# A change to a kernel

A Trainium2 kernel in raw Bass. Each change is traced through the code before it is run; then its result is given, and at the end why.

## The inputs

From the reference program:

~~~python
kernel_name = 'mk_adaln_d1_jaxref_r4_f4c4b8'
_drawn_inputs = setup_inputs
def setup_inputs(seed: int=0):
    np.random.seed(seed)
    _w = jnp.asarray
    def _L0_attn_setup():
        import jax, jax.numpy as jnp
        import numpy as np
        B, N, D_IN, D_OUT, H = (2, 512, 256, 256, 16)
        HEAD_DIM = D_OUT // H
        key = jax.random.key(seed)
        ks = jax.random.split(key, 8)
        s = 0.02
        return {'x': jax.random.normal(ks[0], (B, N, D_IN), dtype=jnp.float32), 'Wq': jax.random.normal(ks[1], (D_IN, D_OUT), dtype=jnp.float32) * s, 'Wk': jax.random.normal(ks[2], (D_IN, D_OUT), dtype=jnp.float32) * s, 'Wv': jax.random.normal(ks[3], (D_IN, D_OUT), dtype=jnp.float32) * s, 'Wo': jax.random.normal(ks[4], (D_OUT, D_OUT), dtype=jnp.float32) * s, 'bo': jnp.zeros((D_OUT,), dtype=jnp.float32), 'w': jax.random.uniform(ks[5], (H,), dtype=jnp.float32), 'v': jax.random.uniform(ks[6], (H,), dtype=jnp.float32)}
    _L0_attn_in = _L0_attn_setup()
    def _L0_ffn_setup():
        import jax, jax.numpy as jnp
        import numpy as np
        B, S, D = (4, 1024, 256)
        DD = 4 * D
        N_EXPERTS = 8
        CAPACITY = 1.0
        LN_EPS = 1e-05
        key = jax.random.key(seed)
        ks = jax.random.split(key, 8)
        s1 = 1.0 / np.sqrt(D)
        s2 = 1.0 / np.sqrt(DD)
        return {'x': jax.random.normal(ks[0], (B, S, D), jnp.float32), 'gate_w': jax.random.normal(ks[1], (N_EXPERTS, D), jnp.float32) * 0.02, 'ln_w': jnp.ones((D,), jnp.float32), 'ln_b': jnp.zeros((D,), jnp.float32), 'fc1s': jax.random.normal(ks[2], (N_EXPERTS, DD, D), jnp.float32) * s1, 'b1s': jax.random.normal(ks[3], (N_EXPERTS, DD), jnp.float32) * s1, 'fc2s': jax.random.normal(ks[4], (N_EXPERTS, D, DD), jnp.float32) * s2, 'b2s': jax.random.normal(ks[5], (N_EXPERTS, D), jnp.float32) * s2}
    _L0_ffn_in = _L0_ffn_setup()
    _L0_c = _w((lambda *s: np.random.randn(*s).astype(np.float32) * 0.05)(2, 256))
    _L0_wmod = _w((lambda *s: np.random.randn(*s).astype(np.float32) * 0.05)(256, 6 * 256) * 256 ** (-0.5))
    _d = {'L0_attn_x': _L0_attn_in['x'], 'L0_attn_Wq': _L0_attn_in['Wq'], 'L0_attn_Wk': _L0_attn_in['Wk'], 'L0_attn_Wv': _L0_attn_in['Wv'], 'L0_attn_Wo': _L0_attn_in['Wo'], 'L0_attn_bo': _L0_attn_in['bo'], 'L0_attn_w': _L0_attn_in['w'], 'L0_attn_v': _L0_attn_in['v'], 'L0_ffn_gate_w': _L0_ffn_in['gate_w'], 'L0_ffn_ln_w': _L0_ffn_in['ln_w'], 'L0_ffn_ln_b': _L0_ffn_in['ln_b'], 'L0_ffn_fc1s': _L0_ffn_in['fc1s'], 'L0_ffn_b1s': _L0_ffn_in['b1s'], 'L0_ffn_fc2s': _L0_ffn_in['fc2s'], 'L0_ffn_b2s': _L0_ffn_in['b2s'], 'L0_c': _L0_c, 'L0_wmod': _L0_wmod}
    _x0 = _d['L0_attn_x']
    _d['L0_attn_x'] = jax.random.normal(jax.random.fold_in(jax.random.key(seed), 1), (2, 2048, 256), dtype=_x0.dtype)
    del _x0
    return _d
def setup_inputs(seed=0):
    import zlib
    import numpy as np
    out = dict(_drawn_inputs(seed))
    spreads = {'L0_attn_bo': (0.0, 0.322), 'L0_ffn_ln_w': (1.0, 0.6), 'L0_ffn_ln_b': (0.0, 2.0)}
    factors = {'L0_attn_Wq': 8.0,
     'L0_attn_Wk': 8.0,
     'L0_attn_Wv': 8.0,
     'L0_attn_Wo': 8.0,
     'L0_attn_w': 8.0,
     'L0_attn_v': 8.0,
     'L0_ffn_b1s': 49.429,
     'L0_ffn_b2s': 64.0}
    for name, (base, spread) in spreads.items():
        noise = np.random.default_rng([zlib.crc32(name.encode()), seed]).standard_normal(out[name].shape)
        drawn = base * np.exp(spread * noise) if base else spread * noise
        out[name] = jnp.asarray(drawn.astype(out[name].dtype))
    for name, factor in factors.items():
        out[name] = (out[name] * factor).astype(out[name].dtype)
    return out
~~~

## The kernel

This version passes the check below. Parts that the changes do not touch are left out, as marked.

~~~python
from contextlib import ExitStack
import concourse.bass as bass
from concourse import mybir
F32 = mybir.dt.float32
BF16 = mybir.dt.bfloat16
I32 = mybir.dt.int32
U32 = mybir.dt.uint32
ALU = mybir.AluOpType
ACT = mybir.ActivationFunctionType
AX = mybir.AxisListType
P = 128
B, N, D = 2, 2048, 256
H = 16
HD = D // H
TOK = B * N
NT = TOK // P
BT = N // P
KC = D // P
E = 8
F = 4 * D
FC = F // P
CAP = TOK // E
# ... lines 23 to 25 left out
LN_GROUP = 4
NG = NT // LN_GROUP
GW = LN_GROUP * P
# ... lines 29 to 31 left out
VW = 32
# ... lines 33 to 35 left out
def adaln_block(nc, x, c_t, wmod, wq, wk, wv, wo, bo, dist_w, dist_v, gate_t, ln_w, ln_b,
                fc1_t, b1, fc2_t, b2, consts, out):
    ctx = ExitStack()
    with ctx:
        def sb(name, shape, dt=F32):
            return ctx.enter_context(nc.sbuf_tensor(name, shape, dt))
        def ps(name, shape, dt=F32):
            return ctx.enter_context(nc.psum_tensor(name, shape, dt))
        def dram(name, shape, dt):
            return nc.dram_tensor(name, shape, dt, kind="Internal").ap()
        q_split = dram("q_split", (3, D, TOK), BF16)
# ... lines 47 to 52 stand in the diff
        region_c = sb("region_c", [P, NT * D])
        region_s = sb("region_s", [P, 4096])
        region_t = sb("region_t", [P, 4096])
        region_o = sb("region_o", [P, 4096])
# ... lines 57 to 63 stand in the diff
        mask_full = bconst[:, C_FULL:C_FULL + P]
        same_expert = bconst[:, C_SAME:C_SAME + P]
        rows_before = bconst[:, C_BELOW:C_BELOW + P]
        tile_of = bconst[:, C_TILE:C_TILE + NT * E]
# ... lines 68 to 75 left out
        b1_sb = sb("b1_sb", [P, E, FC])
        moments = sb("moments", [P, NT, 2])
        rstd = sb("rstd", [P, NT])
        stacks = region_s[:, :].bitcast(BF16).rearrange("p (b w t) -> p b w t", b=B, w=2)
# ... lines 80 to 85 stand in the diff
                src = q_split[s, bass.ds(h * HD, HD), t0:t0 + N]
                src = bass.AP(tensor=src.tensor, offset=src.offset, ap=[[0, copies], *src.ap])
                sp.dma_start(stacks[first * HD:(first + copies) * HD, b, 0, :], src).then_inc(loaded[b], 16)
            for first, count in ((0, 3), (3, 3), (6, 2)):
                src = k_split[0:count, bass.ds(h * HD, HD), t0:t0 + N]
                sp.dma_start(stacks[first * HD:(first + count) * HD, b, 1, :], src).then_inc(loaded[b], 16)
            src = factor_rows[bass.ds(h, 1), 0:N]
            sp.dma_start(factors[:, b, :], bass.AP(tensor=src.tensor, offset=src.offset, ap=[[1, P], [1, N]])).then_inc(loaded[b], 16)
        with ExitStack() as st, nc.Block() as block:
            sem = lambda name: st.enter_context(nc.semaphore(name))
            ld_x = [sem(f"ld_x{i}") for i in range(4)]
# ... lines 97 to 107 left out
            PB, SPLITS = 3, 4
            psum_xt = st.enter_context(nc.psum_tensor("psum_xt", [P, KC, GW], F32))
            psum_proj = st.enter_context(nc.psum_tensor("psum_proj", [P, PB, GW], F32))
# ... lines 111 to 129 left out
            stats = st.enter_context(nc.sbuf_tensor("stats", [P, NT, 6], F32))
            gtmp = region_p[:, 1536:2048].rearrange("p (i d) -> p i d", i=2)
            XQ = NT // 4
            N_REST = 6
            @block.sync
            def _(sp):
# ... lines 136 to 143 left out
                for u in range(4 * NG):
# ... lines 145 to 155 left out
                    dst = (q_split, k_split)[which]
# ... lines 157 to 161 left out
            def _(pool):
# ... lines 163 to 206 left out
                def deviation(i):
                    act.wait_ge(var_done, i + 1)
                    nc.scalar.activation(rstd[:, i * XQ:(i + 1) * XQ], rstd[:, i * XQ:(i + 1) * XQ],
                                         ACT.Sqrt).then_inc(sqrt_done, 1)
# ... lines 211 to 245 left out
            def _(dve):
# ... lines 247 to 307 left out
                def gate_rows(n):
# ... lines 309 to 318 left out
                    dst = gates[:, b, 2, :] if i else attn_gate[:, b, :]
# ... lines 320 to 352 left out
            def _(pe):
# ... lines 354 to 384 left out
                for g in range(NG):
# ... lines 386 to 406 left out
                    if 1 <= g < 1 + 2 * B:
                        mod_rows(g - 1)
        attention(nc, locals())
# ... lines 410 to 416 stand in the diff
    ROUNDS = 17
    GROUPS = 2 * B
    NR = ROUNDS * GROUPS
    BATCHES = (4, 4, 4, 5)
    NBT = GROUPS * len(BATCHES)
# ... lines 422 to 428 stand in the diff
    for region, counts in packing:
        starts = [sum(counts[:m]) * P for m in range(len(counts))]
        rows.update({nb - 1: region[:, at:at + nb * P] for nb, at in zip(counts, starts)})
    sums = region_o[:, 3584:4096].rearrange("p (i w t) -> p i w t", i=2, w=2)
    weight_slots = [region_p[:, i * SW:(i + 1) * SW] for i in range(4)] + [region_o[:, i * SW:(i + 1) * SW] for i in range(5)]
    firsts = ((12, 13, 14, 15), (8, 9, 10, 11))
    seconds = ((3, 2, 1, 0), (7, 6, 5, 4))
# ... lines 436 to 450 left out
    NS = len(slots)
    slots_of = [[s for s in range(NS) if slots[s][0] == n] for n in range(NTL)]
    first_of = [min(s for s in range(NS) if tiles[slots[s][0]][0] == b) for b in range(B)]
    last_of = [max(s for s in range(NS) if tiles[slots[s][0]][0] == b) for b in range(B)]
    before = [sum(hi - lo for _, lo, hi in slots[:s]) for s in range(NS)]
    due = [at / STREAMS - LEAD for at in before]
    ready = [max(due[s] + (slots[s][2] - slots[s][1]) / STREAMS for s in slots_of[n]) for n in range(NTL)]
    def block_of(r, j):
        long, short = firsts[r // ROUNDS % 2][j], seconds[r // ROUNDS % 2][j]
# ... lines 460 to 465 left out
    for g in range(GROUPS):
        for m, size in enumerate(BATCHES):
            batch_of += [g * len(BATCHES) + m] * size
            batch_end.append(len(batch_of) - 1)
# ... lines 470 to 492 stand in the diff
    events += [(ready[n] + 1.0, "negate", n) for n in pools]
    events += [(ready[n] + 1.01, "prelu", n) for n in prelus]
    events += [(ready[n] + 1.3, "pshift", n) for n in pools]
    events += [(ready[n] + (2.4 if n in pools else 1.2), "mask", n) for n in range(NTL)]
    events.sort()
    order_of_all = sorted((t + h * NR, what, j, h) for h in range(H) for t, what, j in events)
    mask_order = [n for _, what, n in events if what == "mask"]
    masked_to = [mask_order.index(n) + 1 for n in range(NTL)]
    for kind in ("shift", "relu", "negate", "prelu", "pshift"):
# ... lines 502 to 508 left out
    with ExitStack() as st, nc.Block() as block:
        sem = lambda name: st.enter_context(nc.semaphore(name))
        score_done, scaled = sem("score_done"), sem("scaled")
# ... lines 512 to 557 stand in the diff
                    b, t = tiles[n]
                    if j == first_of[b]:
                        pe.wait_ge(loaded[b], h * LOADS + LOADS)
                    pe.wait_ge(scaled, h * NS + (FREE_SCALED + j - SB + 1))
                    nc.tensor.matmul(score_ps[:, j % SB, 0:(hi - lo) * P], stacks[:, b, 0, t * P:(t + 1) * P],
                                     stacks[:, b, 1, lo * P:hi * P], start=True, stop=True).then_inc(score_done, 1)
                elif what == "turn":
# ... lines 565 to 576 stand in the diff
                    g = j // len(BATCHES)
                    b = g // 2
                    if j % len(BATCHES) == 0:
                        pe.wait_ge(pv_saved, h * GROUPS + (FREE_SAVED + g))
                        if g % 2 == 0:
                            pe.wait_ge(values_done[b], h + 1)
                    pe.wait_ge(exp_done, h * NR + (FREE_EXP + batch_end[j] + 1))
                    for r in range(NR):
                        if batch_of[r] == j:
                            for q in range(STREAMS):
                                t, k, short = block_of(r, q)
# ... lines 588 to 599 stand in the diff
            act.sem_inc(exp_done, FREE_EXP)
            act.sem_inc(pv_saved, FREE_SAVED)
            def emit(what, j, h):
                if what == "values":
                    act.wait_ge(pv_done, h * NBT + (FREE_PV - NBT + NBT // B * (j + 1)))
                    nc.scalar.copy(vblock[:, j, :, 0:HD], vals[:, j * BT:(j + 1) * BT, bass.ds(h * HD, HD)]).then_inc(values_done[j], 1)
                elif what == "turn":
# ... lines 607 to 613 stand in the diff
                    lo, hi = m * nb // 2, (m + 1) * nb // 2
                    act.wait_ge(scaled, h * NS + (FREE_SCALED + max(s for s in slots_of[n] if slots[s][1] < hi) + 1))
                    row = rows[tiles[n][1]][:, lo * P:hi * P]
# ... lines 617 to 629 stand in the diff
                    b, t = tiles[n]
                    if j == first_of[b]:
# ... lines 632 to 639 left out
                    nc.vector.tensor_tensor_reduce(out=rows[t][:, lo * P:hi * P], in0=score_ps[:, j % SB, 0:(hi - lo) * P],
                                                   in1=factors[:, b, u0:u0 + (hi - lo) * P], scale=1.0,
                                                   scalar=maxima[:, place - 1, n:n + 1] if place else 0.0, op0=ALU.mult, op1=ALU.max,
                                                   accum_out=maxima[:, place, n:n + 1]).then_inc(scaled, 1)
                elif what == "shift":
# ... lines 645 to 666 stand in the diff
                if what == "negate":
                    wait_top(pool, n, h)
                    nc.gpsimd.tensor_scalar(maxima[:, 4, n:n + 1], top(n), -1.0, 0.0, ALU.mult, ALU.add).then_inc(negated, 1)
                elif what == "prelu":
                    row = rows[tiles[n][1]]
                    nc.gpsimd.tensor_scalar(row, row, LARGEST, 0.0, ALU.min, ALU.max).then_inc(relu_pool, 1)
                elif what == "pshift":
                    if n in prelus:
                        pool.wait_ge(relu_pool, h * len(prelus) + (prelus.index(n) + 1))
                    else:
                        pool.wait_ge(relu_act, h * (2 * len(relus)) + 2 * (relus.index(n) + 1))
                    pool.wait_ge(negated, h * len(pools) + (pools.index(n) + 1))
                    row = rows[tiles[n][1]]
                    nc.gpsimd.tensor_scalar(row, row, maxima[:, 4, n:n + 1], 1.0, ALU.add, ALU.mult).then_inc(shifted_pool, 1)
                elif what == "mask":
                    if n in dshifts:
                        pool.wait_ge(shifted, h * len(dshifts) + (dshifts.index(n) + 1))
                    else:
                        pool.wait_ge(shifted_pool, h * len(pools) + (pools.index(n) + 1))
                    t = tiles[n][1]
                    diagonal = rows[t][:, t * P:(t + 1) * P]
                    nc.gpsimd.affine_select(out=diagonal, in_=diagonal, pattern=[[-1, P]], compare_op=ALU.is_ge, fill=MASKED,
                                            base=P - 1, channel_multiplier=-1).then_inc(masked, 1)
            over_heads(emit)
def mixture(nc, o):
    g_ = lambda *names: [o[k] for k in names]
    x, out, normed, fc1_t, fc2_t, b2 = g_("x", "out", "normed", "fc1_t", "fc2_t", "b2")
# ... lines 694 to 699 stand in the diff
    G = NT // GT
    GB = G // B
    COLS = NT * E
    LOW = 32
    HIGH = CAP // LOW
    DIGITS = 15
# ... lines 706 to 713 stand in the diff
        gbh_done, base_done, normed_done = sem("gbh_done"), sem("base_done"), sem("normed_done")
        st_out, st_normed, st_scores = sem("st_out"), sem("st_normed"), sem("st_scores")
        dve_step, cleared = sem("dve_step2"), sem("cleared2")
        centred, exped, scores_done, scores_turned = sem("centred"), sem("exped"), sem("scores_done"), sem("scores_turned")
        counted, totalled, places_done, places_turned = sem("counted"), sem("totalled"), sem("places_done"), sem("places_turned")
        onehot_done, tokens_mm, tokens_done, idx_moved = sem("onehot_done"), sem("tokens_mm"), sem("tokens_done"), sem("idx_moved")
        ld_weights, gathered = [sem("ld_weights0"), sem("ld_weights1")], [sem("gathered0"), sem("gathered1")]
        idx_copied, y_turned, yt_done = sem("idx_copied"), sem("y_turned"), sem("yt_done")
        fc1_mm, gelu_done, fc2_mm, o_done, scattered = sem("fc1_mm"), sem("gelu_done"), sem("fc2_mm"), sem("o_done"), sem("scattered")
        sum_done, kept_done, gw_step, bits_set = sem("sum_done"), sem("kept_done"), sem("gw_step"), sem("bits_set")
        var_done, sqrt_done = [sem("var1_done"), sem("var2_done")], [sem("sqrt1_done"), sem("sqrt2_done")]
# ... lines 725 to 745 stand in the diff
        found = st.enter_context(nc.sbuf_tensor("found", [P, 2 + 2 * TRIES], I32))
        threshold, digit_found = found[:, 0:1], found[:, 1:2]
        candidates, next_ones = found[:, 2:2 + TRIES], found[:, 2 + TRIES:2 + 2 * TRIES]
# ... lines 749 to 763 stand in the diff
        sides = st.enter_context(nc.sbuf_tensor("sides", [P, B, E, EC], F32))
        kept = st.enter_context(nc.sbuf_tensor("kept", [P, 2, B, EC], F32))
# ... lines 766 to 776 left out
        def over_experts(eng, emit):
# ... lines 778 to 780 left out
            emit(E - 2, E // 2 - 1, 0, True, False)
            emit(E - 1, E // 2 - 1, 1, False, False)
        def at(e, base=0):
# ... lines 784 to 793 stand in the diff
                sp.dma_start(out[t0 * P:t1 * P, :].rearrange("(t p) d -> p t d", p=P), base[:, t0:t1, :]).then_inc(st_out, 16)
                sp.wait_ge(normed_done, g + 1)
                sp.dma_start(normed[t0 * P:t1 * P, 0:D].rearrange("(t p) d -> p t d", p=P), nrm[:, t0:t1, :]).then_inc(st_normed, 16)
            def load(e, i):
                src = fc1_t[at(e), :, :]
                sp.dma_start(w1_sb[i], src.rearrange("o (k p) f -> p (o k) f", p=P)).then_inc(ld_weights[i], 16)
                src = fc2_t[at(e), :, :]
                sp.dma_start(w2_sb[i], src.rearrange("o (f p) d -> p (o f) d", p=P)).then_inc(ld_weights[i], 16)
                src = b2[at(e), :]
# ... lines 803 to 812 left out
            with sp.Fori(0, E // 2 - 1) as i:
                for j in range(2):
                    sp.wait_ge(sum_done, i * (2 * EC) + (2 + (j + 1) * EC))
                    load(2 * i + (2 + j), j)
# ... lines 817 to 844 stand in the diff
                            pe.wait_ge(h2t_done, KC * (g - 1) + k + 1)
# ... lines 846 to 853 stand in the diff
                    else:
                        pe.wait_ge(cleared, 1)
                    for k in range(KC):
                        for i in range(GT):
# ... lines 858 to 865 stand in the diff
                    nc.tensor.transpose(small_ps[:, 0:P], gate_t_sb[:, g % 2, :], ident[:, :]).then_inc(gate_back, 1)
# ... lines 867 to 890 left out
            def turn(n, i):
# ... lines 892 to 896 left out
            def emit(e, n, i, ahead, gathers):
                pe.wait_ge(ld_weights[i], n * 48 + 48)
                pe.wait_ge(yt_done, e * KC + KC)
                for f in range(FC):
                    pe.wait_ge(gelu_done, e * FC + (f + 1))
                    for k in range(KC):
                        last = nc.tensor.matmul(fc1_ps[f % 2][:, :], w1_sb[i][:, k, f * P:(f + 1) * P], yt[:, i, k, :],
                                                start=(k == 0), stop=(k == KC - 1))
                    last.then_inc(fc1_mm, 1)
                if ahead:
                    turn(n + i, 1 - i)
                for c in range(EC):
                    pe.wait_ge(sum_done, e * EC + (c + 1))
                    for f in range(FC):
                        if c == 0 and f >= FC - 2:
                            pe.wait_ge(gelu_done, e * FC + (f + 3))
                        last = nc.tensor.matmul(fc2_ps[c % 2][:, 0:D], hidden[:, f, c * P:(c + 1) * P], w2_sb[i][:, f, :],
                                                start=(f == 0), stop=(f == FC - 1))
                    last.then_inc(fc2_mm, 1)
# ... lines 916 to 918 left out
        def _(act):
            act.sem_inc(gelu_done, 2)
# ... lines 921 to 958 stand in the diff
                    last.then_inc(normed_done, 1)
            act.wait_ge(centred, 1)
            nc.scalar.activation(scores[:, :, :, :], scores[:, :, :, :], ACT.Exp).then_inc(exped, 1)
            nc.scalar.copy(row_f[:, :], row_of).then_inc(row_copied, 1)
# ... lines 963 to 965 left out
            def emit(e, n, i, ahead, gathers):
                for f in range(FC):
                    act.wait_ge(fc1_mm, e * FC + (f + 1))
                    nc.scalar.activation(hidden[:, f, :], fc1_ps[f % 2][:, :], ACT.Gelu_apprx_tanh,
                                         bias=b1_sb[:, at(e), f].rearrange("p o -> p o")).then_inc(gelu_done, 1)
            over_experts(act, emit)
        @block.vector
        def _(dve):
# ... lines 974 to 982 left out
            def norm(lvl, g, src):
                t0, t1 = g * GT, (g + 1) * GT
# ... lines 985 to 990 left out
                nc.vector.tensor_scalar_add(rst[:, lvl, t0:t1], mom[:, lvl, t0:t1, 1], EPS).then_inc(var_done[lvl], 1)
            def rest_of_norm(lvl, g, done):
                t0, t1 = g * GT, (g + 1) * GT
# ... lines 994 to 1023 stand in the diff
            dve.wait_ge(logits_done, G)
            every = scores[:, :, :, :].rearrange("p h t e -> p (h t) e")
            step(nc.vector.tensor_reduce(row_stat[:, 0, :], every, AX.X, ALU.max))
            nc.vector.tensor_tensor(every, every, row_stat[:, 0, :].unsqueeze(2).to_broadcast([P, NT, E]), ALU.subtract).then_inc(centred, 1)
# ... lines 1028 to 1096 left out
            def emit(e, n, i, ahead, gathers):
# ... lines 1098 to 1124 left out
        def _(pool):
            nc.gpsimd.iota(bits[:, :, :], [[0, DIGITS], [1, TRIES]], base=1, channel_multiplier=0).then_inc(bits_set, 1)
            nc.gpsimd.iota(powers[:, :, :], [[2, DIGITS], [0, TRIES]], base=0, channel_multiplier=0).then_inc(bits_set, 1)
            for s in range(G + 3):
                if s < G:
                    g = s
                    t0, t1 = g * GT, (g + 1) * GT
# ... lines 1132 to 1150 left out
            def emit(e, n, i, ahead, gathers):
                for c in range(EC):
                    pool.wait_ge(o_done, e * EC + (c + 1))
                    pool.sem_inc(passed_pool, 1)
                    nc.gpsimd.indirect_dma_start(out, bass.IndirectOffsetOnAxis(ap=idx_cur[:, i, c:c + 1], axis=0),
                                                 o_sb[:, i, c, :], None, compute_op=ALU.add).then_inc(scattered, 16)
                pool.wait_ge(scattered, e * (16 * EC) + 16 * EC)
                pool.sem_inc(passed_pool, 1)
                if gathers:
                    gather(e + 2, i)
# ... lines 1161 to 1205 left out
~~~

## The check

Each version is built for the chip and then run in the instruction-level simulator with its race detector on. The run must end, and the outputs must be finite and agree with the reference within bounds. A version can fail by a data race, a semaphore race, a deadlock, NaN or inf, wrong values, a read of memory that it has not written, or a refusal by the build. The simulator fills memory that was never written with NaN and refuses most reads of bytes that still belong to an earlier tile.

## Change 1, to the kernel above

~~~diff
--- before.py
+++ after.py
@@ -47,6 +47,7 @@
         k_split = dram("k_split", (3, D, TOK), BF16)
         factor_rows = dram("factor_rows", (H, RW), F32)
         normed = dram("normed", (TOK, NW), F32)
+        heads_out = dram("heads_out", (H, HD + 1, TOK), F32)
         region_x = sb("region_x", [P, NT * D])
         region_a = sb("region_a", [P, 8192])
         region_v = sb("region_v", [P, NT * D])
@@ -57,7 +58,7 @@
         region_p = sb("region_p", [P, 2048])
         xs = region_x[:, :].rearrange("p (t d) -> p t d", d=D)
         vals = region_v[:, :].rearrange("p (t d) -> p t d", d=D)
-        context = region_c[:, :].rearrange("p (t d) -> p t d", d=D)
+        context = region_c[:, :].rearrange("p (g k t) -> p g k t", g=NG, k=KC)
         ident = sb("ident", [P, P])
         bconst = sb("bconst", [P, C_W], BF16)
         ident_b = bconst[:, C_ID:C_ID + P]
@@ -80,6 +81,31 @@
         factors = region_t[:, :].rearrange("p (b t) -> p b t", b=B)
         vblock = sb("vblock", [P, B, BT, VW])
         loaded = [ctx.enter_context(nc.semaphore("loaded0")), ctx.enter_context(nc.semaphore("loaded1"))]
+        dumped = [ctx.enter_context(nc.semaphore("dumped0")), ctx.enter_context(nc.semaphore("dumped1"))]
+        ld_heads = [ctx.enter_context(nc.semaphore(f"ld_heads{g}")) for g in range(NG)]
+        ctx_normed = ctx.enter_context(nc.semaphore("ctx_normed"))
+        ld_x2 = [ctx.enter_context(nc.semaphore(f"ld_x2_{i}")) for i in range(4)]
+        sums_of = [region_t[:, 0:1024], region_t[:, 1024:2048], region_s[:, 0:1024], region_s[:, 1024:2048]]
+        sums_of += [region_a[:, g * 1024:(g + 1) * 1024] for g in range(NG // B, NG)]
+        def load_heads(sp, g, k):
+            src = heads_out[k * (H // KC):(k + 1) * (H // KC), 0:HD, g * GW:(g + 1) * GW]
+            sp.dma_start(context[:, g, k, :], src).then_inc(ld_heads[g], 16)
+        def load_sums(sp, g, k):
+            src = heads_out[k * (H // KC):(k + 1) * (H // KC), HD, g * GW:(g + 1) * GW]
+            src = bass.AP(tensor=src.tensor, offset=src.offset, ap=[src.ap[0], [0, HD], src.ap[1]])
+            sp.dma_start(sums_of[g][:, k * GW:(k + 1) * GW], src).then_inc(ld_heads[g], 16)
+        def load_x2(sp, x, i):
+            quarter = NT // 4
+            sp.dma_start(xs[:, i * quarter:(i + 1) * quarter, :],
+                         x[i * quarter * P:(i + 1) * quarter * P, :].rearrange("(t p) d -> p t d", p=P)).then_inc(ld_x2[i], 16)
+        HEADS_LOADS, DUMPED = 16 * 2 * KC, 16 * 4
+        def normalise(nc, dve, g, inverted):
+            done = g % (NG // B) + 1
+            dve.wait_ge(ld_heads[g], HEADS_LOADS)
+            nc.vector.reciprocal(sums_of[g], sums_of[g]).then_inc(inverted, 1)
+            dve.wait_ge(inverted, done)
+            both = context[:, g, :, :].rearrange("p k t -> p (k t)")
+            nc.vector.tensor_tensor(both, both, sums_of[g], ALU.mult).then_inc(ctx_normed, 1)
         def load_head(sp, h, b):
             t0 = b * N
             for first, s, copies in ((0, 0, 3), (3, 1, 3), (6, 2, 2)):
@@ -410,7 +436,9 @@
         mixture(nc, locals())
 def attention(nc, o):
     region_x, region_a, region_o, region_p = (o[k] for k in ("region_x", "region_a", "region_o", "region_p"))
-    vals, context, ident = o["vals"], o["context"], o["ident"]
+    x, vals, ident, heads_out = o["x"], o["vals"], o["ident"], o["heads_out"]
+    dumped, load_heads, load_sums, load_x2, normalise = (o[k] for k in ("dumped", "load_heads", "load_sums", "load_x2", "normalise"))
+    DUMPED = o["DUMPED"]
     stacks, factors, vblock, loaded, load_head = (o[k] for k in ("stacks", "factors", "vblock", "loaded", "load_head"))
     SB, SW = 4, 512
     STREAMS = 4
@@ -422,7 +450,6 @@
     TB = 3
     LEAD = 18.5
     PV_LAG = 2.3
-    BACK_LAG = 3.2
     LOADS = 7 * 16
     packing = ((region_x, (16, 15, 14, 13, 6)), (region_a, (12, 11, 10, 9, 8, 7, 5, 2)), (region_o[:, 2560:3584], (4, 3, 1)))
     rows = {}
@@ -470,23 +497,17 @@
     in_batch = [r - (batch_end[k - 1] + 1 if k else 0) for r, k in enumerate(batch_of)]
     def weight(r):
         return weight_slots[in_batch[r] + (4 if batch_of[r] % 2 else 0)]
-    back_time = [(g + 1) * ROUNDS - 1 + PV_LAG + BACK_LAG for g in range(GROUPS)]
-    ring = sorted([(float(r), "turn", r) for r in range(NR)] + [(t % NR, "back", g) for g, t in enumerate(back_time)])
-    NRING = len(ring)
-    assert NRING % TB == 0
-    ring_at = {(what, j): m for m, (_, what, j) in enumerate(ring)}
     dshifts = [n for n in range(NTL) if tiles[n][1] in ON_DVE]
     relus = [n for n in range(NTL) if tiles[n][1] in RELU_ON_ACT]
     pools = [n for n in range(NTL) if tiles[n][1] not in ON_DVE]
     prelus = [n for n in pools if n not in relus]
-    FREE_SCALED, FREE_TURNED, FREE_EXP, FREE_PV, FREE_SAVED, FREE_BACK, FREE_NORM = SB, NR // 2, TB, NBT, 1, 2, 1
+    FREE_SCALED, FREE_TURNED, FREE_EXP, FREE_PV, FREE_SAVED = SB, NR // 2, TB, NBT, 1
     events = [(float(r), "turn", r) for r in range(NR)]
     events += [(due[s], "score", s) for s in range(NS)]
     events += [(batch_end[k] + PV_LAG, "pv", k) for k in range(NBT)]
     events += [((g + 1) * ROUNDS - 1 + PV_LAG + 0.9, "save", g) for g in range(GROUPS)]
-    events += [(back_time[g], "back", g) for g in range(GROUPS)]
-    events += [(back_time[g] + 0.6, "recip", g) for g in range(GROUPS)]
-    events += [(back_time[g] + 1.7, "norm", g) for g in range(GROUPS)]
+    events += [((g + 1) * ROUNDS - 1 + PV_LAG + 1.4, "dump", g) for g in range(GROUPS)]
+    events += [(due[last_of[b]] + 1, "load", b) for b in range(B)]
     events += [(NR // B * (b + 1) - 1 + PV_LAG + 1.1 - NR, "values", b) for b in range(B)]
     events += [(ready[n] + 0.35, "shift", n) for n in dshifts]
     events += [(ready[n] + 0.5 + 0.6 * m, "relu", 2 * n + m) for n in relus for m in range(2)]
@@ -512,46 +533,55 @@
         shifted, relu_act, relu_pool, negated, shifted_pool, masked = (
             sem("shifted"), sem("relu_act"), sem("relu_pool"), sem("negated"), sem("shifted_pool"), sem("masked"))
         turned, exp_done, pv_done, pv_saved = sem("turned"), sem("exp_done"), sem("pv_done"), sem("pv_saved")
-        back_done, recip_done, norm_done = sem("back_done"), sem("recip_done"), sem("norm_done")
+        inverted = sem("inverted")
         values_done = [sem("values_done0"), sem("values_done1")]
         score_ps = st.enter_context(nc.psum_tensor("score_ps", [P, SB, SW], F32))
         turn_ps = st.enter_context(nc.psum_tensor("turn_ps", [P, TB, SW], F32))
         pv_ps = st.enter_context(nc.psum_tensor("pv_ps", [P, 4, P], F32))
         maxima = st.enter_context(nc.sbuf_tensor("maxima", [P, 5, NTL], F32))
-        crec = st.enter_context(nc.sbuf_tensor("crec", [P, 2, 2, STREAMS], F32))
         def top(n):
             return maxima[:, len(slots_of[n]) - 1, n:n + 1]
         def wait_top(eng, n, h):
             eng.wait_ge(scaled, h * NS + (FREE_SCALED + slots_of[n][-1] + 1))
-        def wait_ring(eng, what, j, h):
-            if what == "back" and j == GROUPS - 1 and h == H - 1:
-                return
-            m = ring_at[what, j]
-            _, kind, i = ring[m - TB]
-            back = 0 if m >= TB else 1
-            if what == "back" and j == GROUPS - 1:
-                back -= 1
-            if kind == "turn":
-                eng.wait_ge(exp_done, h * NR + (FREE_EXP + i + 1 - back * NR))
-            else:
-                if i == GROUPS - 1:
-                    back += 1
-                eng.wait_ge(norm_done, h * GROUPS + (FREE_NORM + i + 1 - back * GROUPS))
+        def over_heads(emit):
+            for _, what, j, h in order_of_all:
+                emit(what, j, h)
         @block.sync
         def _(sp):
             load_head(sp, 0, 1)
-            for h in range(H - 1):
-                for b in range(B):
-                    sp.wait_ge(scaled, h * NS + (FREE_SCALED + last_of[b] + 1))
-                    load_head(sp, h + 1, b)
-        def over_heads(emit):
-            for _, what, j, h in order_of_all:
-                emit(what, j, h)
+            def emit(what, j, h):
+                if what == "load" and h < H - 1:
+                    sp.wait_ge(scaled, h * NS + (FREE_SCALED + last_of[j] + 1))
+                    load_head(sp, h + 1, j)
+                elif what == "dump":
+                    sp.wait_ge(pv_saved, h * GROUPS + (FREE_SAVED + j + 1))
+                    for q in range(STREAMS):
+                        long, short = (j // 2 * BT + t[j % 2][q] for t in (firsts, seconds))
+                        dst = heads_out[h, 0:HD + 1, long * P:(long + 1) * P]
+                        dst = bass.AP(tensor=dst.tensor, offset=dst.offset, ap=[dst.ap[0], [(short - long) * P, 2], dst.ap[1]])
+                        sp.dma_start(dst, sums[VW * q:VW * q + HD + 1, j % 2, :, :]).then_inc(dumped[j % 2], 16)
+                    if (h, j) == (H // KC, 0):
+                        for i in range(2):
+                            sp.wait_ge(dumped[i], DUMPED * B * h)
+                        for g in range(NG):
+                            load_heads(sp, g, 0)
+                    if (h, j) == (H - 1, 1):
+                        sp.wait_ge(scaled, h * NS + (FREE_SCALED + last_of[0] + 1))
+                        for i in range(2):
+                            sp.wait_ge(dumped[i], DUMPED * (B * h + 1))
+                        for g in range(NG // B):
+                            load_heads(sp, g, 1)
+                            for k in range(KC):
+                                load_sums(sp, g, k)
+                    if (h, j) == (H - 1, 2):
+                        sp.wait_ge(turned, FREE_TURNED + H * NR - ROUNDS)
+                        for i in range(3):
+                            load_x2(sp, x, i)
+            over_heads(emit)
         @block.tensor
         def _(pe):
             pe.sem_inc(turned, FREE_TURNED)
             pe.sem_inc(pv_done, FREE_PV)
-            pe.sem_inc(back_done, FREE_BACK)
             def emit(what, j, h):
                 if what == "score":
                     n, lo, hi = slots[j]
@@ -565,12 +595,12 @@
                     b = j // (NR // B)
                     if j % ROUNDS == 0:
                         pe.wait_ge(masked, h * NTL + max(masked_to[number[b, block_of(j, q)[0]]] for q in range(STREAMS)))
-                    wait_ring(pe, what, j, h)
+                    pe.wait_ge(exp_done, h * NR + (FREE_EXP + j + 1 - TB))
                     for q in range(STREAMS):
                         t, k, short = block_of(j, q)
                         if short and k == 0:
                             pe.wait_ge(masked, h * NTL + masked_to[number[b, t]])
-                        last = nc.tensor.transpose(turn_ps[:, ring_at[what, j] % TB, q * P:(q + 1) * P],
+                        last = nc.tensor.transpose(turn_ps[:, (h * NR + j) % TB, q * P:(q + 1) * P],
                                                    rows[t][:, k * P:(k + 1) * P], ident[:, :])
                     last.then_inc(turned, 1)
                 elif what == "pv":
@@ -588,12 +618,6 @@
                                 last = nc.tensor.matmul(pv_ps[VW * q:VW * (q + 1), short, :], vblock[:, b, k, :],
                                                         weight(r)[:, q * P:(q + 1) * P], start=(k == 0), stop=(k == t))
                     last.then_inc(pv_done, 1)
-                elif what == "back":
-                    pe.wait_ge(pv_saved, h * GROUPS + (FREE_SAVED + j + 1))
-                    wait_ring(pe, what, j, h)
-                    for w in range(2):
-                        last = nc.tensor.transpose(turn_ps[:, ring_at[what, j] % TB, w * P:(w + 1) * P], sums[:, j % 2, w, :], ident[:, :])
-                    last.then_inc(back_done, 1)
             over_heads(emit)
         @block.scalar
         def _(act):
@@ -607,7 +631,7 @@
                     act.wait_ge(turned, h * NR + (FREE_TURNED + j + 1))
                     if in_batch[j] == 0:
                         act.wait_ge(pv_done, h * NBT + (FREE_PV + batch_of[j] - 1))
-                    nc.scalar.activation(weight(j), turn_ps[:, ring_at[what, j] % TB, :], ACT.Exp).then_inc(exp_done, 1)
+                    nc.scalar.activation(weight(j), turn_ps[:, (h * NR + j) % TB, :], ACT.Exp).then_inc(exp_done, 1)
                 elif what == "relu":
                     n, m = j // 2, j % 2
                     nb = tiles[n][1] + 1
@@ -617,13 +641,13 @@
                     nc.scalar.activation(row, row, ACT.Relu).then_inc(relu_act, 1)
                 elif what == "save":
                     act.wait_ge(pv_done, h * NBT + (FREE_PV + len(BATCHES) * (j + 1)))
-                    act.wait_ge(back_done, h * GROUPS + (FREE_BACK + j - 1))
+                    if h or j >= 2:
+                        act.wait_ge(dumped[j % 2], DUMPED * (h * B + j // 2))
                     nc.scalar.copy(sums[:, j % 2, :, :], pv_ps[:, 0:2, ::-1]).then_inc(pv_saved, 1)
             over_heads(emit)
         @block.vector
         def _(dve):
             dve.sem_inc(scaled, FREE_SCALED)
-            dve.sem_inc(norm_done, FREE_NORM)
             def emit(what, j, h):
                 if what == "score":
                     n, lo, hi = slots[j]
@@ -645,22 +669,9 @@
                     wait_top(dve, j, h)
                     row = rows[tiles[j][1]]
                     nc.vector.tensor_scalar(row, row, 0.0, top(j), ALU.max, ALU.subtract).then_inc(shifted, 1)
-                elif what == "recip":
-                    dve.wait_ge(back_done, h * GROUPS + (FREE_BACK + j + 1))
-                    turned_back = turn_ps[:, ring_at["back", j] % TB, 0:2 * P].rearrange("p (w q d) -> p w q d", w=2, q=STREAMS)
-                    nc.vector.reciprocal(crec[:, j % 2, :, :], turned_back[:, :, :, HD]).then_inc(recip_done, 1)
-                elif what == "norm":
-                    b = j // 2
-                    dve.wait_ge(recip_done, h * GROUPS + (j + 1))
-                    turned_back = turn_ps[:, ring_at["back", j] % TB, 0:2 * P].rearrange("p (w q d) -> p w q d", w=2, q=STREAMS)
-                    for w, at in enumerate((b * BT + firsts[j % 2][0], b * BT + seconds[j % 2][-1])):
-                        src, inv = turned_back[:, w, :, 0:HD], crec[:, j % 2, w, :]
-                        if w == 1:
-                            src, inv = src[:, ::-1, :], inv[:, ::-1]
-                        last = nc.vector.tensor_tensor(context[:, at:at + STREAMS, bass.ds(h * HD, HD)], src,
-                                                       inv.unsqueeze(2).to_broadcast([P, STREAMS, HD]), ALU.mult)
-                    last.then_inc(norm_done, 1)
             over_heads(emit)
+            for g in range(NG // B):
+                normalise(nc, dve, g, inverted)
         @block.gpsimd
         def _(pool):
             def emit(what, n, h):
@@ -694,6 +705,9 @@
     xs, context, ident, gates, gate_sb = g_("xs", "context", "ident", "gates", "gate_sb")
     wo_gated, bo_gated, lnw_sb, lnb_sb, b1_sb = g_("wo_gated", "bo_gated", "lnw_sb", "lnb_sb", "b1_sb")
     same_expert, rows_before, tile_of, row_of = g_("same_expert", "rows_before", "tile_of", "row_of")
+    dumped, load_heads, load_sums, load_x2, normalise = g_("dumped", "load_heads", "load_sums", "load_x2", "normalise")
+    DUMPED = o["DUMPED"]
+    ld_x, ctx_normed, region_c = g_("ld_x2", "ctx_normed", "region_c")
     region_a, region_v, region_s, region_t, region_o, region_p, region_x = g_(
         "region_a", "region_v", "region_s", "region_t", "region_o", "region_p", "region_x")
     GT = 4
@@ -706,8 +720,7 @@
     TRIES = 3
     with ExitStack() as st, nc.Block() as block:
         sem = lambda name: st.enter_context(nc.semaphore(name))
-        ld_x = [sem(f"ld_x2_{i}") for i in range(4)]
-        xb_done, ctx_turned, ctxt_done, proj_done = sem("xb_done"), sem("ctx_turned"), sem("ctxt_done"), sem("proj_done")
+        xb_done, proj_done, inverted = sem("xb_done"), sem("proj_done"), sem("inverted2")
         x2_done, rstd1_done, z_done, h2_done, rstd2_done = sem("x2_done"), sem("rstd1_done"), sem("z_done"), sem("h2_done"), sem("rstd2_done")
         h2_turned, h2t_done, gate_mm, gate_saved, gate_back, logits_done = (
             sem("h2_turned"), sem("h2t_done"), sem("gate_mm"), sem("gate_saved"), sem("gate_back"), sem("logits_done"))
@@ -725,21 +738,20 @@
         passed_pool = sem("passed_pool2")
         high_done, row_copied = sem("high_done"), sem("row_copied")
         bank = [st.enter_context(nc.psum_tensor(f"bank{i}", [P, 512], F32)) for i in range(8)]
-        ctx_ps, h2_ps, gate_ps, small_ps = bank[0:2], bank[2:4], bank[6], bank[7]
-        proj_ps = [bank[4 + i][:, :].rearrange("p (t d) -> p t d", d=D) for i in range(2)]
+        h2_ps, gate_ps, small_ps = bank[2:4], bank[6], bank[7]
+        proj_ps = [[bank[at + i][:, :].rearrange("p (t d) -> p t d", d=D) for i in range(2)] for at in (4, 0)]
         y_ps, fc1_ps, fc2_ps = bank[0:2], bank[2:4], bank[4:6]
-        ctxt = region_s[:, 0:2048].rearrange("p (i k t) -> p i k t", i=2, k=KC)
         h2t = region_s[:, 2048:4096].rearrange("p (i k t) -> p i k t", i=2, k=KC)
         h2 = region_a[:, :].rearrange("p (t d) -> p t d", d=D)
         base = region_v[:, :].rearrange("p (t d) -> p t d", d=D)
-        nrm = context
-        stats = region_t[:, 0:NT * 6].rearrange("p (t s) -> p t s", s=6)
-        mom = region_t[:, 192:192 + 2 * NT * 2].rearrange("p (l t s) -> p l t s", l=2, s=2)
-        rst = region_t[:, 320:320 + 2 * NT].rearrange("p (l t) -> p l t", l=2)
-        nmr = region_t[:, 384:384 + 2 * NT].rearrange("p (l t) -> p l t", l=2)
-        gate_t_sb = region_t[:, 512:512 + 2 * P].rearrange("p (i t) -> p i t", i=2)
-        scores = region_t[:, 1024:1024 + COLS].rearrange("p (h t e) -> p h t e", h=2, e=E)
-        row_stat = region_t[:, 1280:1280 + 2 * NT].rearrange("p (i t) -> p i t", i=2)
+        nrm = region_c[:, :].rearrange("p (t d) -> p t d", d=D)
+        stats = region_t[:, 2048:2048 + NT * 6].rearrange("p (t s) -> p t s", s=6)
+        mom = region_t[:, 2240:2240 + 2 * NT * 2].rearrange("p (l t s) -> p l t s", l=2, s=2)
+        rst = region_t[:, 2368:2368 + 2 * NT].rearrange("p (l t) -> p l t", l=2)
+        nmr = region_t[:, 2432:2432 + 2 * NT].rearrange("p (l t) -> p l t", l=2)
+        gate_t_sb = region_t[:, 2560:2560 + 2 * P].rearrange("p (i t) -> p i t", i=2)
+        scores = region_t[:, 3072:3072 + COLS].rearrange("p (h t e) -> p h t e", h=2, e=E)
+        row_stat = region_t[:, 3328:3328 + 2 * NT].rearrange("p (i t) -> p i t", i=2)
         def tokens(i):
             return region_p[:, i * 256:(i + 1) * 256]
         scores_t, above, equal, chosen, run, zeros, trash = (tokens(i) for i in range(7))
@@ -749,15 +761,15 @@
         bits = st.enter_context(nc.sbuf_tensor("bits", [P, DIGITS, TRIES], I32))
         count_b = st.enter_context(nc.sbuf_tensor("count_b", [P, 2 * TRIES + 4], BF16))
         count_f = st.enter_context(nc.sbuf_tensor("count_f", [P, 4], F32))
-        high = region_t[:, 1536:1536 + COLS // 2].bitcast(BF16)
-        low = region_t[:, 1664:1664 + COLS // 2].bitcast(BF16)
+        high = region_t[:, 3584:3584 + COLS // 2].bitcast(BF16)
+        low = region_t[:, 3712:3712 + COLS // 2].bitcast(BF16)
         place_i = region_p[:, 0:3 * COLS].bitcast(I32).rearrange("p (i c) -> p i c", i=3)
-        high_hot = region_t[:, 2048:4096].bitcast(BF16).rearrange("p (r c) -> p r c", r=HIGH)
+        high_hot = region_t[:, 0:2048].bitcast(BF16).rearrange("p (r c) -> p r c", r=HIGH)
         low_hot = region_o[:, :].bitcast(BF16).rearrange("p (r c) -> p r c", r=LOW)
         token_of = region_s[:, :].bitcast(BF16).rearrange("p (s r c) -> p s r c", r=HIGH, s=2)
         row_f = st.enter_context(nc.sbuf_tensor("row_f", [P, 1], F32))
         idx_low = st.enter_context(nc.sbuf_tensor("idx_low", [LOW, E, HIGH], U32))
-        idx_f = region_t[0:LOW, 1792:1792 + E * HIGH].rearrange("p (e r) -> p e r", e=E)
+        idx_f = region_t[0:LOW, 3840:3840 + E * HIGH].rearrange("p (e r) -> p e r", e=E)
         powers = st.enter_context(nc.sbuf_tensor("powers", [P, DIGITS, TRIES], I32))
         idx_all = st.enter_context(nc.sbuf_tensor("idx_all", [P, E, EC], U32))
         idx_cur = st.enter_context(nc.sbuf_tensor("idx_cur", [P, 2, EC], U32))
@@ -784,10 +796,13 @@
             return bass.ds(e + base, 1) if not isinstance(e, int) else slice(e + base, e + base + 1)
         @block.sync
         def _(sp):
-            XQ = NT // 4
-            for i in range(4):
-                sp.dma_start(xs[:, i * XQ:(i + 1) * XQ, :],
-                             x[i * XQ * P:(i + 1) * XQ * P, :].rearrange("(t p) d -> p t d", p=P)).then_inc(ld_x[i], 16)
+            load_x2(sp, x, 3)
+            for i in range(2):
+                sp.wait_ge(dumped[i], DUMPED * B * H)
+            for g in range(GB, G):
+                load_heads(sp, g, 1)
+                for k in range(KC):
+                    load_sums(sp, g, k)
             for g in range(G):
                 t0, t1 = g * GT, (g + 1) * GT
                 sp.wait_ge(base_done, g + 1)
@@ -817,28 +832,19 @@
             sp.wait_ge(scattered, 16 * EC * E)
         @block.tensor
         def _(pe):
-            for s in range(G + 5):
+            for s in range(G + 4):
                 if s < G:
                     g = s
-                    for k in range(KC):
-                        if g:
-                            pe.wait_ge(ctxt_done, KC * (g - 1) + k + 1)
-                        for i in range(GT):
-                            last = nc.tensor.transpose(ctx_ps[k][:, i * P:(i + 1) * P],
-                                                       context[:, g * GT + i, k * P:(k + 1) * P], ident[:, :])
-                        last.then_inc(ctx_turned, 1)
-                if 0 <= s - 1 < G:
-                    g = s - 1
-                    pe.wait_ge(ctxt_done, KC * (g + 1))
-                    if g:
-                        pe.wait_ge(x2_done, g)
+                    pe.wait_ge(ctx_normed, g + 1)
+                    if g >= 2:
+                        pe.wait_ge(x2_done, g - 1)
                     for i in range(GT):
                         for k in range(KC):
-                            last = nc.tensor.matmul(proj_ps[i // 2][:, i % 2, :], ctxt[:, g % 2, k, i * P:(i + 1) * P],
+                            last = nc.tensor.matmul(proj_ps[g % 2][i // 2][:, i % 2, :], context[:, g, k, i * P:(i + 1) * P],
                                                     wo_gated[:, g // GB, k, :], start=(k == 0), stop=(k == KC - 1))
                     last.then_inc(proj_done, 1)
-                if 0 <= s - 3 < G:
-                    g = s - 3
+                if 0 <= s - 2 < G:
+                    g = s - 2
                     pe.wait_ge(h2_done, g + 1)
                     for k in range(KC):
                         if g:
@@ -846,8 +852,8 @@
                         for i in range(GT):
                             last = nc.tensor.transpose(h2_ps[k][:, i * P:(i + 1) * P], h2[:, g * GT + i, k * P:(k + 1) * P], ident[:, :])
                         last.then_inc(h2_turned, 1)
-                if 0 <= s - 4 < G:
-                    g = s - 4
+                if 0 <= s - 3 < G:
+                    g = s - 3
                     pe.wait_ge(h2t_done, KC * (g + 1))
                     if g:
                         pe.wait_ge(gate_saved, g)
@@ -858,8 +864,8 @@
                             last = nc.tensor.matmul(gate_ps[32 * i:32 * i + E, 0:P], gate_sb[:, k, :],
                                                     h2t[:, g % 2, k, i * P:(i + 1) * P], start=(k == 0), stop=(k == KC - 1))
                     last.then_inc(gate_mm, 1)
-                if 0 <= s - 5:
-                    g = s - 5
+                if 0 <= s - 4:
+                    g = s - 4
                     pe.wait_ge(gate_saved, g + 1)
                     if g:
                         pe.wait_ge(logits_done, g)
@@ -921,38 +927,31 @@
             def deviation(lvl, g):
                 act.wait_ge(var_done[lvl], g + 1)
                 nc.scalar.activation(rst[:, lvl, g * GT:(g + 1) * GT], rst[:, lvl, g * GT:(g + 1) * GT], ACT.Sqrt).then_inc(sqrt_done[lvl], 1)
-            for s in range(G + 5):
-                if s < G:
-                    g = s
-                    for k in range(KC):
-                        act.wait_ge(ctx_turned, KC * g + k + 1)
-                        if g >= 2:
-                            act.wait_ge(proj_done, g - 1)
-                        nc.scalar.copy(ctxt[:, g % 2, k, :], ctx_ps[k][:, :]).then_inc(ctxt_done, 1)
+            for s in range(G + 4):
+                if 0 <= s - 1 < G:
+                    deviation(0, s - 1)
                 if 0 <= s - 2 < G:
-                    deviation(0, s - 2)
-                if 0 <= s - 3 < G:
-                    deviation(1, s - 3)
-                    g = s - 3
+                    deviation(1, s - 2)
+                    g = s - 2
                     for k in range(KC):
                         act.wait_ge(h2_turned, KC * g + k + 1)
                         if g >= 2:
                             act.wait_ge(gate_mm, g - 1)
                         nc.scalar.copy(h2t[:, g % 2, k, :], h2_ps[k][:, :]).then_inc(h2t_done, 1)
-                if 0 <= s - 2 < G:
-                    g = s - 2
+                if 0 <= s - 1 < G:
+                    g = s - 1
                     act.wait_ge(rstd1_done, g + 1)
                     for t in range(g * GT, (g + 1) * GT):
                         last = nc.scalar.activation(h2[:, t, :], xs[:, t, :], ACT.Identity, bias=nmr[:, 0, t:t + 1], scale=rst[:, 0, t:t + 1])
                     last.then_inc(z_done, 1)
-                if 0 <= s - 4 < G:
-                    g = s - 4
+                if 0 <= s - 3 < G:
+                    g = s - 3
                     act.wait_ge(gate_mm, g + 1)
                     if g >= 2:
                         act.wait_ge(gate_back, g - 1)
                     nc.scalar.copy(gate_t_sb[:, g % 2, :], gate_ps[:, 0:P]).then_inc(gate_saved, 1)
-                if 0 <= s - 3 < G:
-                    g = s - 3
+                if 0 <= s - 2 < G:
+                    g = s - 2
                     act.wait_ge(rstd2_done, g + 1)
                     for t in range(g * GT, (g + 1) * GT):
                         last = nc.scalar.activation(nrm[:, t, :], h2[:, t, :], ACT.Identity, bias=nmr[:, 1, t:t + 1], scale=rst[:, 1, t:t + 1])
@@ -994,30 +993,32 @@
                 dve.wait_ge(sqrt_done[lvl], g + 1)
                 step(nc.vector.reciprocal(rst[:, lvl, t0:t1], rst[:, lvl, t0:t1]))
                 nc.vector.scalar_tensor_tensor(nmr[:, lvl, t0:t1], mom[:, lvl, t0:t1, 0], -1.0, rst[:, lvl, t0:t1], ALU.mult, ALU.mult).then_inc(done, 1)
-            for s in range(G + 5):
+            for s in range(G + 4):
+                if 0 <= s - 1 < G:
+                    rest_of_norm(0, s - 1, rstd1_done)
                 if 0 <= s - 2 < G:
-                    rest_of_norm(0, s - 2, rstd1_done)
-                if 0 <= s - 3 < G:
-                    rest_of_norm(1, s - 3, rstd2_done)
-                if 0 <= s - 1 < G:
-                    g = s - 1
+                    rest_of_norm(1, s - 2, rstd2_done)
+                if 0 <= s < G:
+                    g = s
                     t0, t1 = g * GT, (g + 1) * GT
                     dve.wait_ge(proj_done, g + 1)
                     dve.wait_ge(xb_done, g + 1)
-                    nc.vector.tensor_tensor(xs[:, t0:t0 + 2, :], xs[:, t0:t0 + 2, :], proj_ps[0], ALU.add)
-                    nc.vector.tensor_tensor(xs[:, t0 + 2:t1, :], xs[:, t0 + 2:t1, :], proj_ps[1], ALU.add).then_inc(x2_done, 1)
+                    nc.vector.tensor_tensor(xs[:, t0:t0 + 2, :], xs[:, t0:t0 + 2, :], proj_ps[g % 2][0], ALU.add)
+                    nc.vector.tensor_tensor(xs[:, t0 + 2:t1, :], xs[:, t0 + 2:t1, :], proj_ps[g % 2][1], ALU.add).then_inc(x2_done, 1)
                     dve.wait_ge(x2_done, g + 1)
                     norm(0, g, xs)
-                if 0 <= s - 2 < G:
-                    g = s - 2
+                if 0 <= s - 1 < G:
+                    g = s - 1
                     b, t0, t1 = g // GB, g * GT, (g + 1) * GT
                     dve.wait_ge(z_done, g + 1)
                     step(nc.vector.tensor_tensor(h2[:, t0:t1, :], h2[:, t0:t1, :], gates[:, b, 1, :].unsqueeze(1).to_broadcast([P, GT, D]), ALU.mult))
                     nc.vector.tensor_tensor(h2[:, t0:t1, :], h2[:, t0:t1, :], gates[:, b, 0, :].unsqueeze(1).to_broadcast([P, GT, D]), ALU.add).then_inc(h2_done, 1)
                     dve.wait_ge(h2_done, g + 1)
                     norm(1, g, h2)
-                if 0 <= s - 5:
-                    g = s - 5
+                if GB <= s + 1 < G:
+                    normalise(nc, dve, s + 1, inverted)
+                if 0 <= s - 4:
+                    g = s - 4
                     dve.wait_ge(gate_back, g + 1)
                     nc.vector.tensor_copy(scores[:, :, 2 * g:2 * g + 2, :].rearrange("p h t e -> p t h e"),
                                           small_ps[:, 0:P].rearrange("p (t h r) -> p t h r", t=2, h=2)[:, :, :, 0:E]).then_inc(logits_done, 1)
~~~

### Trace

1. Diff, hunk by hunk.
- Adds DRAM `heads_out` (16, 17, 4096).
- `context` in `region_c` becomes (g k t).
- Adds `dumped`, `ld_heads`, `ctx_normed`, `ld_x2`, `sums_of` and the helper functions.
- Attention drops the "back", "recip" and "norm" events and the mixed ring. It gains "dump" and "load" on SP. `turn_ps` is indexed by (h*NR+j)%3, and save waits on `dumped`.
- DVE ends attention with four `normalise` calls.
- Mixture drops the context transposes, double-buffers `proj_ps` over banks 4,5 and 0,1, moves `region_t` views by 2048 columns, and shortens its pipeline by one stage.

2. Turn ring. PE waits `exp_done >= h*NR + (FREE_EXP + j + 1 - TB)`. With FREE_EXP = TB = 3 preloaded, real exps number at least h*68+j-2, so global exp h*68+j-3 is finished. That is the last user of bank slot (h*68+j)%3. For h=0, j=0 the wait is 1 against a preload of 3. For h=1, j=0 the slot is 68%3=2, last used by exp 65, and the wait gives 66 exps. Both engines use the same index, and the formula carries on across heads.

3. Dump layout. Does the data land at the right token and head? `sums[VW*q:VW*q+HD+1, j%2, :, :]` is [17, 2, 128]. The destination is [TOK,17], [(short-long)*128, 2], [1,128]. For j=0, q=0: long 12, short 3, step -1152, so w=0 goes to tile 12 and w=1 to tile 3. The removed code put w=1 at `seconds[..][-1]` with q reversed, so q=0 went to tile 3 as well. j=2 adds 16 tiles. Each element is named once and stays in bounds: 12*128-1152=384. The negative step is in DRAM; the Trainium skill does not say that a DMA refuses one. That leaves a small residual doubt.

4. `dumped` counts. Four DMAs of 16 give 64 per dump, and each parity dumps twice per head. Save (h,j) waits 64*(2h+j//2): (0,2) waits 64, (1,0) waits 128, (15,3) waits 64*31=1984. Each is the exact total of all earlier same-parity dumps, and the next dump waits for that save through `pv_saved >= h*4+1+j+1`. So in-flight increments cannot stand in for missing ones. The four DMAs sharing one semaphore are awaited only at their full total.

5. First read-back, at (8,0). SP waits `DUMPED * B * h` = 1024 on both semaphores. On `dumped[0]`, dump (8,0) is already in flight; could its increments satisfy the wait early? Save (8,0) itself waited 1024 and that dump waited for the save, so the value was already reached. On `dumped[1]`, dump (8,1) comes later on SP. Heads 0..7 have landed. The reads cover heads 0..7 and the flying write is head 8, so they are disjoint.

6. Read-back at (15,1). The target 64*31=1984 is exactly dumps (15,0) and (15,1), which complete batch 0 (groups g=0..3). Sums go to `region_t[:, 0:2048]`, the factors of b=0, and `region_s[:, 0:2048]`, the stacks of b=0 (4096 bf16 = 2048 words). `scaled` through `last_of[0]` of head 15 closes the factor reads and, through `score_done`, the PE reads. No head 16 is loaded. Dump (15,2) writes tokens 2048 and up, disjoint from these reads.

7. Shapes of the loads. `load_heads` moves [8,16,512] into [128,512], the same flattening as `load_head`. Partition p is head 8k+p//16, dim p%16, that is feature 128k+p, which matches `wo_gated[:, b, k, :]`. `load_sums` inserts [0,16] after the head dim, giving each head's denominator row HD to its 16 partitions; a source may repeat. `ld_heads[g]` receives 4*16=64 = HEADS_LOADS.

8. Early x loads at (15,2). They write `region_x` columns 0..6143. Rows there: t=15 at 0, t=14 at 2048, t=13 at 3968, t=12 at 5760..7423, t=5 at 7424. The wait `turned >= FREE_TURNED + H*NR - ROUNDS` leaves only the last 17 turns, group 3, with tiles 8..11 and 7..4. Row 5 is outside the written range; rows 12..15 had their last reads in group 2. Quarter 3 is loaded in mixture. This tempting overwrite is safe.

9. Deadlock on SP. Events are walked in time order. Dump at 19.7 waits save at 19.2. Load waits a DVE score one unit earlier. The (15,2) wait needs turn 50, at 50 against 53.7. The b=0 load (about 16) precedes the next head's first score (49.5); the b=1 load (about 50) precedes 83.5. Save waits only older dumps. Every edge points backwards in event time, so no cycle.

10. `normalise`. In attention g=0..3 use `inverted` 1..4. In mixture `GB <= s + 1 < G` gives s=3..6, groups 4..7, with a new semaphore and g%4+1 = 1..4. `ctx_normed` goes 1..8. PE at s=4 waits 5, and DVE makes it at s=3, before it waits for proj 4. Reciprocal and product are SBUF, fp32, [128,1024], starting on one partition quadrant.

11. Mixture memory. `sums_of[4..7]` are `region_a` 4096..8191, exactly h2 groups 4..7. z(g) is written after rstd1(g), x2(g), proj(g) and `ctx_normed` g+1, hence after the product read the sums. `nrm` group g is columns g*1024.., the same as context group g, and follows proj(g) by the same chain. h2t keeps `region_s` 2048 and up. The moved `region_t` views keep their relative places within 2048..3967, with `high_hot` at 0..2047; sums 0 and 1 were consumed in attention. The hidden lines 766 to 776 cannot be checked.

12. PSUM. proj(g) waits `x2_done >= g-1`, so x2(g-2), the last reader of that pair, is done. The two groups in a bank run to stop one after another, so `first_mm` clears no open sum. Banks 0 and 1 pass to `y_ps` only after routing, which follows the last x2 on DVE.

13. Stage shift, middle trip s=5. PE: proj 5, h2 turn 3, gate 2, gate back 1. ACT: deviation(0,4), deviation(1,3), h2t 3, z 4, gate copy 2, norm 3. DVE: rest(0,4), rest(1,3), x2 5, h2 4, normalise 6, logits 1. h2 turn 3 needs h2_done 4, made at DVE s=4. Gate 2 needs h2t 2, made at ACT s=4. Last trip s=11 gives g=7 for logits. Pool puts xb(s) first; its unseen base lines cannot be judged. SP waits only on `dumped` (2048 each, the exact final total) before its stores, so it closes no cycle.

14. Weighing. No fault is found. The riskiest new access is the x load over score rows while attention runs, closed by `sp.wait_ge(turned, FREE_TURNED + H * NR - ROUNDS)`. Residual doubt lies in the negative DRAM step and in hidden lines. The forecast is a pass.

Verdict before the run: it passes the check (chance of passing: 80 in 100).

### Result

The version passed the check. It also gave the right result on a Trainium2 chip.

## Why change 1 passed

A near version failed with a semaphore race:

~~~text
SemaphoreRace: Activation (I-14929) waits for semaphore $102 dumped >= 64, which can be met by SP (I-1114) (incremented it to 16), SP (I-1115) (incremented it to 32), SP (I-1116) (incremented it to 48), SP (I-1117) (incremented it to 64) and also by SP (I-1119) (incremented it to 80), SP (I-1120) (incremented it to 96), SP (I-1121) (incremented it to 112), SP (I-1122) (incremented it to 128): on hardware the wait may pass after either.
~~~

From that version to this one:

~~~diff
--- before.py
+++ after.py
@@ -82,5 +82,5 @@
         vblock = sb("vblock", [P, B, BT, VW])
         loaded = [ctx.enter_context(nc.semaphore("loaded0")), ctx.enter_context(nc.semaphore("loaded1"))]
-        dumped = ctx.enter_context(nc.semaphore("dumped"))
+        dumped = [ctx.enter_context(nc.semaphore("dumped0")), ctx.enter_context(nc.semaphore("dumped1"))]
         ld_heads = [ctx.enter_context(nc.semaphore(f"ld_heads{g}")) for g in range(NG)]
         ctx_normed = ctx.enter_context(nc.semaphore("ctx_normed"))
@@ -560,12 +560,14 @@
                         dst = heads_out[h, 0:HD + 1, long * P:(long + 1) * P]
                         dst = bass.AP(tensor=dst.tensor, offset=dst.offset, ap=[dst.ap[0], [(short - long) * P, 2], dst.ap[1]])
-                        sp.dma_start(dst, sums[VW * q:VW * q + HD + 1, j % 2, :, :]).then_inc(dumped, 16)
+                        sp.dma_start(dst, sums[VW * q:VW * q + HD + 1, j % 2, :, :]).then_inc(dumped[j % 2], 16)
                     if (h, j) == (H // KC, 0):
-                        sp.wait_ge(dumped, DUMPED * GROUPS * h)
+                        for i in range(2):
+                            sp.wait_ge(dumped[i], DUMPED * B * h)
                         for g in range(NG):
                             load_heads(sp, g, 0)
                     if (h, j) == (H - 1, 1):
                         sp.wait_ge(scaled, h * NS + (FREE_SCALED + last_of[0] + 1))
-                        sp.wait_ge(dumped, DUMPED * (GROUPS * h + 2))
+                        for i in range(2):
+                            sp.wait_ge(dumped[i], DUMPED * (B * h + 1))
                         for g in range(NG // B):
                             load_heads(sp, g, 1)
@@ -641,5 +643,5 @@
                     act.wait_ge(pv_done, h * NBT + (FREE_PV + len(BATCHES) * (j + 1)))
                     if h or j >= 2:
-                        act.wait_ge(dumped, DUMPED * (h * GROUPS + j - 1))
+                        act.wait_ge(dumped[j % 2], DUMPED * (h * B + j // 2))
                     nc.scalar.copy(sums[:, j % 2, :, :], pv_ps[:, 0:2, ::-1]).then_inc(pv_saved, 1)
             over_heads(emit)
@@ -796,5 +798,6 @@
         def _(sp):
             load_x2(sp, x, 3)
-            sp.wait_ge(dumped, DUMPED * H * NG // B)
+            for i in range(2):
+                sp.wait_ge(dumped[i], DUMPED * B * H)
             for g in range(GB, G):
                 load_heads(sp, g, 1)
~~~

The fragile place is the reuse of the two halves of `sums`. Save (0,2) overwrites half 0, so all four DMAs of dump (0,0) must have finished reading it. Dump (0,1) can be in flight at that moment, because saves (0,0) and (0,1) wait for no dump.

The near version counted both in one `dumped`. Its message shows this: the Activation wait for 64 can be met by SP I-1114 to I-1117, or by I-1119 to I-1122. These are the first eight increments of `dumped`, so dumps (0,0) and (0,1), and `DUMPED * (h * GROUPS + j - 1)` is 64 only for save (0,2).

The deciding rule is in the DMA skill page: DMAs from one issuing engine do not finish in order, and two in flight on one semaphore can fill each other's count. The message applies it.

Here `.then_inc(dumped[j % 2], 16)` gives each half its own count, and save waits `DUMPED * (h * B + j // 2)`. That is the full total of earlier same-parity dumps: 64 for (0,2), 128 for (1,0), 1984 for (15,3). The next dump of that parity waits for its save through `pv_saved`, so no later increment can stand in. The SP waits before the read-backs, 1024 at (8,0), 1984 at (15,1) and 2048 in the mixture, are likewise the exact per-parity totals of the dumps that they need. At (8,0) dump (8,0) is already issued on `dumped[0]`, but save (8,0) had waited for the same 1024 before that dump could issue.

The trace in hindsight. The forecast was right. Step 4 decided it: per-parity totals, with the next same-parity dump held behind its save. Steps 5 and 6 carried this to the read-backs.

Step 13 is false in "SP waits only on `dumped` (2048 each, the exact final total) before its stores": `sp.wait_ge(base_done, g + 1)` also precedes every store. The loads of x, heads and sums are all issued before that wait, so the finding stands.

Step 14 ranks the x load as riskiest, while the near version broke at step 4's place. The pass, with the right result on the chip, settles step 3's doubt about the negative DRAM step. Steps 11 and 13 name left-out lines. Step 12's claim about routing and step 9's load times also rest partly on left-out lines.

To carry over. When a change stages data through alternating buffer halves emptied by DMA, check that each wait for a half counts all of that half's earlier DMAs, and that every increment of that semaphore which it does not count is ordered after the wait or after the increments that it counts.
